# A change to a kernel

A Trainium2 kernel in Tile. Each change is traced through the code before it is run; then its result is given, and at the end why.

## The inputs

From the reference program:

~~~python
kernel_name = 'mk_macaron_d1_jaxref_r8_e16eb8'
_drawn_inputs = setup_inputs
def setup_inputs(seed: int=0):
    np.random.seed(seed)
    _w = jnp.asarray
    def _L0_attn_setup():
        import jax, jax.numpy as jnp
        import numpy as np
        B, S, E, H, G = (2, 256, 256, 16, 4)
        D = E // H
        key = jax.random.key(seed)
        ks = jax.random.split(key, 7)
        scale = 1.0 / np.sqrt(E)
        x = jax.random.normal(ks[0], (B, S, E), dtype=jnp.float32)
        Wq = jax.random.normal(ks[1], (H, E, D), dtype=jnp.float32) * scale
        bq = jax.random.normal(ks[2], (H, D), dtype=jnp.float32) * 0.02
        Wk = jax.random.normal(ks[3], (G, E, D), dtype=jnp.float32) * scale
        bk = jax.random.normal(ks[4], (G, D), dtype=jnp.float32) * 0.02
        Wv = jax.random.normal(ks[5], (G, E, D), dtype=jnp.float32) * scale
        bv = jax.random.normal(ks[6], (G, D), dtype=jnp.float32) * 0.02
        return {'x': x, 'Wq': Wq, 'bq': bq, 'Wk': Wk, 'bk': bk, 'Wv': Wv, 'bv': bv}
    _L0_attn_in = _L0_attn_setup()
    def _L0_ffn_setup():
        import jax, jax.numpy as jnp
        import numpy as np
        D_MODEL = 256
        D_EXPERT = 1024
        EPS = 1e-08
        def ternary_quant(w):
            scale = jnp.mean(jnp.abs(w)) + EPS
            q = jnp.clip(jnp.round(w / scale), -1.0, 1.0) * scale
            return w + jax.lax.stop_gradient(q - w)
        key = jax.random.key(seed)
        k_x, k_up, k_gate, k_down = jax.random.split(key, 4)
        std_in = 1.0 / np.sqrt(D_MODEL)
        std_exp = 1.0 / np.sqrt(D_EXPERT)
        return {'x': jax.random.normal(k_x, (4, 256, D_MODEL), dtype=jnp.float32), 'W_up': jax.random.normal(k_up, (D_EXPERT, D_MODEL), dtype=jnp.float32) * std_in, 'W_gate': jax.random.normal(k_gate, (D_EXPERT, D_MODEL), dtype=jnp.float32) * std_in, 'W_down': jax.random.normal(k_down, (D_MODEL, D_EXPERT), dtype=jnp.float32) * std_exp}
    _L0_ffn_in = _L0_ffn_setup()
    _d = {'L0_attn_x': _L0_attn_in['x'], 'L0_attn_Wq': _L0_attn_in['Wq'], 'L0_attn_bq': _L0_attn_in['bq'], 'L0_attn_Wk': _L0_attn_in['Wk'], 'L0_attn_bk': _L0_attn_in['bk'], 'L0_attn_Wv': _L0_attn_in['Wv'], 'L0_attn_bv': _L0_attn_in['bv'], 'L0_ffn_W_up': _L0_ffn_in['W_up'], 'L0_ffn_W_gate': _L0_ffn_in['W_gate'], 'L0_ffn_W_down': _L0_ffn_in['W_down']}
    _x0 = _d['L0_attn_x']
    _d['L0_attn_x'] = jax.random.normal(jax.random.fold_in(jax.random.key(seed), 1), (16, 256, 256), dtype=_x0.dtype)
    del _x0
    return _d
def setup_inputs(seed=0):
    import zlib
    import numpy as np
    out = dict(_drawn_inputs(seed))
    spreads = {}
    factors = {'L0_attn_bq': 8.0, 'L0_attn_bk': 8.0}
    for name, (base, spread) in spreads.items():
        noise = np.random.default_rng([zlib.crc32(name.encode()), seed]).standard_normal(out[name].shape)
        drawn = base * np.exp(spread * noise) if base else spread * noise
        out[name] = jnp.asarray(drawn.astype(out[name].dtype))
    for name, factor in factors.items():
        out[name] = (out[name] * factor).astype(out[name].dtype)
    return out
~~~

## The kernel

This version passes the check below.

~~~python
from contextlib import ExitStack
import concourse.bass as bass
import concourse.tile as tile
from concourse import mybir
from concourse.masks import make_identity
from concourse._compat import with_exitstack
F32 = mybir.dt.float32
F16 = mybir.dt.float16
BF16 = mybir.dt.bfloat16
I32 = mybir.dt.int32
AF = mybir.ActivationFunctionType
ALU = mybir.AluOpType
AX = mybir.AxisListType
PSUM = bass.MemoryType.PSUM
DRAM = bass.MemoryType.DRAM
P = 128
LN_EPS = 1e-5
TERNARY_EPS = 1e-8
MASK = 61440.0
QTOP = 2.0**12
MROW = 2.0**15
WTOP = 2.0**14
ENG_U = "vvvv"
ENG_G = "vapa"
ENG_D = "aaaa"
NUF = "000000"
NWF = "404000"
AHEAD = 6
SILU = 4
LAG_NORM = 7.0
DOWN_AT = 3
DOWN_GAP = 2
LAG_DOWN = 3.0
NACT = 2
NCUT = 4
PINF = 0
NW4 = 0
PRE = 0
USUM = 1
GSUM = 0
PING = 0
HPU = 0
GFIRST = 0
PINF1 = 0
TDA = 1
PINK = 1
KM = 2
KV = 12
PINA = 0
PINM = 1
PINT = 0
NWARM = 12
NWARM2 = 0
NWARM3 = 0
GCUT = 0
NACT0 = 2
EARLY_F = 3
EARLY_A = 2
LAG_LOAD0 = 12.0
LAG_ROWS0 = 5.0
HP_PARTS = 1000
HP_CAUSAL = 0
HP_NORM = 0
HP_FFN = 0
C1 = 1
C2 = 4
C3 = 5
TD = 6
DR = 6
DS = 2
PM = 9
LAG_NORM0 = 10.0
DOWN_AT0 = 5
DOWN_GAP0 = 1
GU = 1
QKV_LEAD = 11
LAG_ANORM = 6.0
LAG_LOAD = 12.0
GAP_PEAK = 1.0
PEAKS = 2
LAG_PARTS = 1.5
LAG_ROWS = 4.0
G1 = 1
G2 = 1
G3 = 1
GAP_EXP = 1.0
LAG_MAX = 5.0
LAG_PROB = 3.0
PACE = 1.2
PACE_START = 10.0
NORM = 1024.0
@with_exitstack
def macaron_kernel(
    ctx: ExitStack,
    tc: tile.TileContext,
    x: bass.AP,
    w_upT: bass.AP,
    w_gateT: bass.AP,
    w_downT: bass.AP,
    w_qkv: bass.AP,
    b_qkv: bass.AP,
    out: bass.AP,
):
    nc = tc.nc
    B, S, E = x.shape
    F = w_upT.shape[1]
    G, D = 4, 16
    H = E // D
    EC, FC = E // P, F // P
    TT = 512 // P
    NSB = B * S // 512
    NP = 4
    KP = NP * D
    KR = KP + 32
    U = S // 4
    PLAIN, EVEN, ODD = range(3)
    scale = 1.0 / D**0.5
    assert S == 2 * P and H * D == E
    x_t = x.rearrange("(n s) (t p) e -> n p (s t) e", s=2, t=2)
    out_t = out.rearrange("(n s) (t p) e -> n p (s t) e", s=2, t=2)
    const = ctx.enter_context(tc.tile_pool(name="const", bufs=1))
    small = ctx.enter_context(tc.tile_pool(name="small", bufs=4))
    psum = ctx.enter_context(tc.tile_pool(name="psum", bufs=8, space=PSUM))
    def bank(shape, name, dtype=F32):
        t = psum.tile([P, 2048 // mybir.dt.size(dtype)], dtype, tag="ps", name=name)
        n = 1
        for d in shape[1:]:
            n *= d
        v = t[: shape[0], :n]
        if len(shape) == 3:
            v = v.rearrange("p (a b) -> p a b", a=shape[1])
        elif len(shape) == 4:
            v = v.rearrange("p (a b c) -> p a b c", a=shape[1], b=shape[2])
        return v
    xs = [const.tile([P, TT, E], F32, tag=f"x{n}", name=f"x{n}") for n in range(NSB)]
    tu = const.tile([P, EC, F], F16, tag="tu", name="tu")
    tg = const.tile([P, EC, F], F16, tag="tg", name="tg")
    td = const.tile([P, FC, E], F16, tag="td", name="td")
    bqkv = const.tile([P, 3], F32, tag="bqkv", name="bqkv")
    wparts = const.tile([P, 2, EC, 3 * P], F16, tag="wparts", name="wparts")
    unscale = const.tile([P, 3], F32, tag="unscale", name="unscale")
    exp_scale = const.tile([P, 1], F32, tag="exp_scale", name="exp_scale")
    fp = ctx.enter_context(tc.tile_pool(name="fp", bufs=3))
    ap_ = ctx.enter_context(tc.tile_pool(name="ap", bufs=2))
    NBUF = 3
    NVAL = 3
    raw = [const.tile([P, H * S // 2], F32, tag=f"Qs{i}", name=f"Qs{i}") for i in range(NBUF)]
    wu = raw[0].rearrange("p (c f) -> p c f", c=EC)
    wg = raw[1].rearrange("p (c f) -> p c f", c=EC)
    wd = raw[2].rearrange("p (c e) -> p c e", c=FC)
    QS = [r.bitcast(F16).rearrange("p (t h q) -> p t h q", t=2, h=H) for r in raw]
    wqkv = ap_.tile([P, 3, 512], F32, tag="pT", name="wqkv", bufs=3)[:, :EC, : 3 * P]
    def load_x(n):
        nc.sync.dma_start(xs[n], x_t[n])
    load_x(0)
    for w, w_t in ((wu, w_upT), (wg, w_gateT)):
        for i in range(NCUT if w is wu or GCUT else 1):
            nn = NCUT if w is wu or GCUT else 1
            cut = slice(i * F // nn, (i + 1) * F // nn)
            nc.sync.dma_start(w[:, :, cut], w_t.rearrange("(c p) f -> p c f", p=P)[:, :, cut])
    load_x(1)
    nc.sync.dma_start(wd, w_downT.rearrange("(c p) e -> p c e", p=P))
    def load_rest():
        nc.sync.dma_start(wqkv, w_qkv.rearrange("(c p) f -> p c f", p=P))
        nc.sync.dma_start(bqkv, b_qkv)
        for n in range(2, NSB):
            load_x(n)
    ident = const.tile([P, P], F32, tag="ident", name="ident")
    make_identity(nc, ident)
    identh = const.tile([P, P], F16, tag="identh", name="identh")
    nc.vector.tensor_copy(identh, ident)
    ones = const.tile([P, P], F32, tag="ones", name="ones")
    nc.vector.memset(ones, 1.0)
    neg_half = const.tile([P, TT], F32, tag="neg_half", name="neg_half")
    nc.vector.memset(neg_half, -0.5)
    def warm(n, name):
        if n:
            pw = bank([P, P], f"warm_{name}")
            for _ in range(n):
                nc.tensor.matmul(pw, ones, ones, start=True, stop=True)
    warm(NWARM, "start")
    def pin(yes, ins):
        if yes:
            tc.keep_in_program_order(ins)
    box = {}
    lnp = ctx.enter_context(tc.tile_pool(name="lnp", bufs=2))
    hp = ctx.enter_context(tc.tile_pool(name="hp", bufs=2))
    dram = ctx.enter_context(tc.tile_pool(name="dram", bufs=2, space=DRAM))
    Ks = [const.tile([KR + 3, G, 3, S], F16, tag=f"ks{i}", name=f"ks{i}") for i in range(NBUF)]
    VT = [const.tile([P, TT, G, 32], F32, tag=f"vt{i}", name=f"vt{i}") for i in range(NVAL)]
    def constant_rows():
        c = ap_.tile([P, 2, 1536], F16, tag="pT", name="constant_rows", bufs=3)
        k, v = c[:, 0, : 3 * S], c[:, 1, :P]
        nc.gpsimd.memset(k[KP:KR], 0.0)
        ku = k[KP:KR].rearrange("p (v u k) -> p v u k", v=3, k=U)
        for which, base in ((EVEN, 0), (ODD, 32)):
            nc.gpsimd.affine_select(
                out=ku[:, which], in_=ku[:, which], pattern=[[0, S // U], [-1, U]],
                compare_op=ALU.is_ge, fill=-MASK, base=base, channel_multiplier=1,
            )
        nc.gpsimd.memset(k[KR : KR + 3], -MROW)
        nc.gpsimd.memset(v[KP:KR], 0.0)
        vj = v[KP:KR].rearrange("p (j b) -> p j b", b=4)
        nc.gpsimd.affine_select(
            out=vj, in_=vj, pattern=[[1, 32], [0, 4]], compare_op=ALU.not_equal,
            fill=MASK, base=0, channel_multiplier=-1,
        )
        for to in Ks:
            nc.sync.dma_start(
                to[KP : KR + 3].rearrange("p g v k -> p g (v k)"),
                k[KP : KR + 3].unsqueeze(1).to_broadcast([KR + 3 - KP, G, 3 * S]),
            )
        box["queries"] = v
    def constant_values():
        for v in VT:
            nc.gpsimd.memset(v, 0.0)
            nc.gpsimd.memset(v[:, :, :, D : D + 1], 1.0)
    def constant_queries():
        for to in QS:
            nc.sync.dma_start(
                to[KP:KR].rearrange("p t h q -> p (t h) q"),
                box["queries"][KP:KR].unsqueeze(1).to_broadcast([32, 2 * H, P]),
            )
    def ternary_sums(w, name):
        if name == "d":
            cuts = [(w[:, : FC // 2], 1), (w[:, FC // 2 :], 1)]
        elif name == "u" or GCUT:
            fq = F // NCUT
            cuts = [(w[:, :, i * fq : (i + 1) * fq], 0 if i % 2 == 0 and not USUM else 1) for i in range(NCUT - 1)]
            h = fq // 2
            cuts += [(w[:, :, (NCUT - 1) * fq : (NCUT - 1) * fq + h], 0), (w[:, :, (NCUT - 1) * fq + h :], 1)]
        else:
            cuts = [(w[:, : EC // 2], GSUM), (w[:, EC // 2 :], 1)]
        part = small.tile([P, len(cuts)], F32, tag="part", name=f"part_{name}")
        for i, (piece, on_scalar) in enumerate(cuts):
            if on_scalar:
                junk = fp.tile([P] + list(piece.shape[1:]), F16, tag="th", name=f"junk_{name}_{i}")
                nc.scalar.activation(junk, piece, AF.Abs, accum_out=part[:, i : i + 1])
            else:
                pin(PING and name == "g", nc.vector.tensor_reduce(
                    part[:, i : i + 1], piece, AX.XY, ALU.add, apply_absolute_value=True
                ))
        return part
    def ternary_scale(w, name, part):
        n = w.shape[1] * w.shape[2]
        allsum = bank([P, part.shape[1]], f"allsum_{name}")
        nc.tensor.matmul(allsum, ones, part, start=True, stop=True)
        tot = small.tile([P, 1], F32, tag="tot", name=f"tot_{name}")
        nc.vector.tensor_reduce(tot, allsum, AX.X, ALU.add)
        s = const.tile([P, 1], F32, tag=f"s_{name}", name=f"s_{name}")
        nc.vector.tensor_scalar(s, tot, 1.0 / (P * n), TERNARY_EPS, ALU.mult, ALU.add)
        hi = small.tile([P, 1], F32, tag="hi", name=f"hi_{name}")
        nc.vector.tensor_scalar(hi, s, 0.5, None, ALU.mult)
        lo = small.tile([P, 1], F32, tag="lo", name=f"lo_{name}")
        nc.vector.tensor_scalar(lo, s, -0.5, None, ALU.mult)
        return s, hi, lo
    def ternary_piece(wi, ti, hi, lo, name):
        engine = {"u": ENG_U, "g": ENG_G, "d": ENG_D}[name[0]][int(name[1])]
        dn = fp.tile([P] + list(wi.shape[1:]), BF16, tag="tmp", name=f"dn_{name}")
        if engine == "a":
            nc.scalar.activation(dn, wi, AF.Relu, bias=lo, scale=-1.0)
            nc.scalar.activation(dn, dn, AF.Sign)
        else:
            by = nc.gpsimd if engine == "p" else nc.vector
            pin(PINT and engine == "v", by.tensor_scalar(dn, wi, lo, None, ALU.is_lt))
        nc.vector.scalar_tensor_tensor(ti, wi, hi, dn, ALU.is_gt, ALU.subtract)
    def norm_stages(n, name, factor, finish, early=False):
        xn = lnp.tile([P, TT, E], F32, tag="xn", name=f"xn_{name}", bufs=1)
        mv = small.tile([P, TT, nc.vector.BN_AGGR_DIM], F32, tag="mv", name=f"mv_{name}")
        rstd = small.tile([P, TT], F32, tag="rstd", name=f"rstd_{name}")
        def stats():
            st = small.tile([P, TT, nc.vector.BN_STATS_DIM], F32, tag="st", name=f"st_{name}")
            for t in range(TT):
                pin(PINA if name[0] == "a" else PINF1 if name in ("f0_1", "f0_2") else PINF if name[:2] == "f0" else 0, nc.vector.bn_stats(st[:, t, :], xs[n][:, t, :]))
            for t in range(TT):
                nc.vector.bn_aggr(mv[:, t, :], st[:, t, :])
            ve = small.tile([P, TT], F32, tag="ve", name=f"ve_{name}")
            nc.vector.tensor_scalar(
                ve, mv[:, :, 1], LN_EPS, 1.0 / (factor * factor), ALU.add, ALU.mult
            )
            nc.gpsimd.tensor_tensor(rstd, ve, neg_half, ALU.pow)
        def normalize():
            on_scalar = 2 if name in ("first", "second") else NACT0 if early else NACT
            shift = small.tile([P, TT], F32, tag="shift", name=f"shift_{name}")
            nc.vector.scalar_tensor_tensor(shift, mv[:, :, 0], -1.0, rstd, ALU.mult, ALU.mult)
            for t in range(TT):
                if t < on_scalar:
                    nc.scalar.activation(
                        xn[:, t, :], xs[n][:, t, :], AF.Identity,
                        bias=shift[:, t : t + 1], scale=rstd[:, t : t + 1],
                    )
                else:
                    nc.vector.tensor_scalar(
                        xn[:, t, :], xs[n][:, t, :], mv[:, t, 0:1], rstd[:, t : t + 1],
                        ALU.subtract, ALU.mult,
                    )
        return [stats, normalize] + [lambda f=f: f(xn) for f in finish]
    def ffn_norm(n, name, tag="xT", early=False):
        parts = lnp.tile([P, 2, EC, TT, P], F16, tag="xparts", name=f"xparts_{name}")
        xT = lnp.tile([P, 2 * EC * TT, P], F16, tag=tag, name=f"xT_{name}", bufs=2 if tag == "xT" else 1)
        def high(xn):
            nc.scalar.copy(parts[:, 0].rearrange("p c t e -> p t c e"), xn.rearrange("p t (c e) -> p t c e", c=EC))
        def low(xn):
            nc.gpsimd.tensor_tensor(
                parts[:, 1].rearrange("p c t e -> p t c e"),
                xn.rearrange("p t (c e) -> p t c e", c=EC),
                parts[:, 0].rearrange("p c t e -> p t c e"), ALU.subtract,
            )
            nc.sync.dma_start(xT, parts.rearrange("p a c t e -> p (a c t e)"), transpose=True)
        view = xT.rearrange("p (a c t) q -> p a c (t q)", a=2, c=EC)
        return view, norm_stages(n, name, NORM, [high, low], early)
    def early_norm(n, name):
        xT = lnp.tile([P, 2 * EC * TT, P], F16, tag="xT", name=f"xT_{name}")
        view = xT.rearrange("p (a c t) q -> p a c (t q)", a=2, c=EC)
        def transposed(xn):
            for c in range(EC):
                pt = bank([P, TT, P], f"xt_{name}_{c}")
                for t in range(TT):
                    nc.tensor.transpose(pt[:, t, :], xn[:, t, c * P : (c + 1) * P], ident)
                p2 = pt.rearrange("p t q -> p (t q)")
                nc.scalar.copy(view[:, 0, c, :], p2)
                nc.vector.tensor_tensor(view[:, 1, c, :], p2, view[:, 0, c, :], ALU.subtract)
        return view, norm_stages(n, name, NORM, [transposed])
    waiting = []
    def later(k, fn):
        waiting.append([k, fn])
    def urgent(yes, fn):
        if not yes:
            return fn
        def wrapped(*args):
            with tc.high_priority(yes):
                fn(*args)
        return wrapped
    def tick():
        nonlocal waiting
        due = []
        keep = []
        for w in waiting:
            w[0] -= 1
            (due if w[0] <= 0 else keep).append(w)
        waiting = keep
        for w in due:
            w[1]()
    def stagger(stages, gaps=None):
        at = 0
        for i, s in enumerate(stages):
            if i == 0:
                s()
            else:
                at += gaps[i - 1] if gaps else 1
                later(at, s)
    scales = {}
    ffn_ready = {}
    def ffn_prepare(key):
        n, p = key
        if key == order[1]:
            view, stages = early_norm(n, "second")
        else:
            view, stages = ffn_norm(n, f"f{p}_{n}", early=p == 0 and n < EARLY_F)
        ffn_ready[key] = view
        return stages
    hidden = {}
    half_done = {}
    def products(key, f, w, acc):
        for c in range(EC):
            for a in range(2):
                nc.tensor.matmul(
                    acc, w[:, c, f * P : (f + 1) * P], ffn_ready[key][:, a, c, :],
                    start=(c == 0 and a == 0), stop=(c == EC - 1 and a == 1),
                )
    def ffn_up(key, f):
        name = f"{key[1]}_{key[0]}_{f}"
        if key == order[0] and f < 6:
            warm(int(NUF[f]), f"u{f}")
        up = bank([P, 512], f"u_{name}")
        products(key, f, tu, up)
        half_done[key, f] = up
    def ffn_unit(key, f):
        n, p = key
        name = f"{p}_{n}_{f}"
        if f == 0:
            hidden[key] = hp.tile([P, FC, 2, 512], F16, tag="hT", name=f"hT_{p}_{n}")
        hT = hidden[key]
        if (key, f) not in half_done:
            ffn_up(key, f)
        up = half_done.pop((key, f))
        gate = bank([P, 512], f"g_{name}")
        if key == order[0] and f < 6:
            warm(int(NWF[f]), f"g{f}")
        products(key, f, tg, gate)
        th = fp.tile([P, 512], F32, tag="th", name=f"th_{name}")
        h = fp.tile([P, 512], F32, tag="h", name=f"h_{name}")
        if key in order[:SILU]:
            nc.scalar.activation(th, up, AF.Silu, scale=scales["one_u"])
            nc.vector.scalar_tensor_tensor(h, gate, scales["per_u"], th, ALU.mult, ALU.mult)
        else:
            nc.scalar.activation(th, up, AF.Tanh, scale=scales["half_u"])
            tmp = fp.tile([P, 512], F32, tag="tmp", name=f"tmp_{name}")
            nc.vector.scalar_tensor_tensor(tmp, th, 1.0, up, ALU.add, ALU.mult)
            nc.vector.scalar_tensor_tensor(
                h, gate, 0.25 / (NORM * NORM), tmp, ALU.mult, ALU.mult
            )
        def split():
            nc.scalar.copy(hT[:, f, 0, :], h)
            nc.gpsimd.tensor_tensor(hT[:, f, 1, :], h, hT[:, f, 0, :], ALU.subtract)
        later(1, urgent(HP_FFN, split))
    def ffn_down(key, t):
        n, p = key
        hT = hidden[key]
        acc = bank([P, E], f"d_{p}_{n}_{t}")
        for f in range(FC):
            for a in range(2):
                nc.tensor.matmul(
                    acc, hT[:, f, a, t * P : (t + 1) * P], td[:, f, :],
                    start=(f == 0 and a == 0), stop=(f == FC - 1 and a == 1),
                )
        xt = xs[n][:, t, :]
        nc.vector.scalar_tensor_tensor(xt, acc, scales["out"], xt, ALU.mult, ALU.add)
        if p == 1:
            nc.sync.dma_start(out_t[n][:, t, :], xt)
    made = {}
    def attention_prepare(n):
        view, stages = ffn_norm(n, f"a_{n}", "xTa", n < EARLY_A)
        made[n] = {"xT": view}
        return stages
    def project(n, j):
        xT = made[n]["xT"]
        ps = bank([P, 512], f"qkv_{n}_{j}")
        terms = [(a, b, c) for a, b in ((0, 0), (0, 1), (1, 0)) for c in range(EC)]
        for i, (a, b, c) in enumerate(terms):
            nc.tensor.matmul(
                ps, wparts[:, a, c, j * P : (j + 1) * P], xT[:, b, c, :],
                start=(i == 0), stop=(i == len(terms) - 1),
            )
        rows = P if j < 2 else G * D
        full = ap_.tile([P, 512], F32, tag="full", name=f"full_{n}_{j}")
        sp = ap_.tile([P, 2, 512], F16, tag="sp", name=f"sp_{n}_{j}")
        if j < 2:
            to = full.rearrange("p (t j b) -> p t j b", t=TT, b=4)
            src = ps.rearrange("p (t b j) -> p t j b", t=TT, b=4)
        else:
            to, src = full, ps
        nc.scalar.activation(
            to, src, AF.Identity, bias=bqkv[:, j : j + 1], scale=unscale[:, j : j + 1]
        )
        if j == 2:
            made[n]["full"] = full
            dr = dram.tile([KP, G, 512], F16, tag="kd", name=f"kd_{n}")
            made[n]["kd"] = dr
        else:
            dr = dram.tile([KP, H // 2, 512], F16, tag=f"qd{j}", name=f"qd{j}_{n}")
            made[n][f"qd{j}"] = dr
        high = sp[:, 0].rearrange("p (t j b) -> p t j b", t=TT, b=4) if j < 2 else sp[:, 0]
        nc.vector.tensor_scalar(
            high[:rows], src[:rows], unscale[:rows, j : j + 1], bqkv[:rows, j : j + 1], ALU.mult, ALU.add
        )
        def last():
            nc.gpsimd.tensor_tensor(sp[:rows, 1, :], full[:rows], sp[:rows, 0, :], ALU.subtract)
            v = dr.rearrange("(r d) h t -> (d h) r t", r=NP)
            src = sp[:rows]
            if j < 2:
                nc.sync.dma_start(v[:, 0:2], src)
                nc.sync.dma_start(v[:, 2:4], src)
            else:
                for r in range(2):
                    nc.sync.dma_start(
                        v[:, 2 * r : 2 * r + 2], src[:, r : r + 1, :].to_broadcast([rows, 2, 512])
                    )
        later(1, last)
    def values(n):
        vT = made[n]["full"]
        pv = bank([P, TT, G, D], f"v_{n}")
        for t in range(TT):
            nc.tensor.transpose(
                pv[:, t].rearrange("p g d -> p (g d)"),
                vT[G * D :, t * P : (t + 1) * P], ident[G * D :, G * D :],
            )
        nc.vector.tensor_copy(VT[n % NVAL][:, :, :, 0:D], pv)
    def load(q):
        n, s = divmod(q, 2)
        Qs, k = QS[q % NBUF], Ks[q % NBUF][0:KP]
        made[n][s] = Qs
        for j in range(2):
            for t in range(2):
                nc.sync.dma_start(
                    Qs[0:KP, t, j * H // 2 : (j + 1) * H // 2, :],
                    made[n][f"qd{j}"][:, :, s * S + t * P : s * S + (t + 1) * P],
                )
        src = made[n]["kd"][:, :, s * S : (s + 1) * S]
        for which in range(3):
            nc.sync.dma_start(k[:, :, which, :], src)
    peaks = {}
    def peak(q, u):
        n, s = divmod(q, 2)
        Qs = made[n][s].rearrange("p t h (j b) -> p t (h j) b", b=4)
        if u == 0:
            peaks[q] = small.tile([P, 10, 8], F32, tag="tops", name=f"tops_{q}", bufs=2)
        sc = bank([P, 8, U], f"s_{q}_{u}")
        k = Ks[q % NBUF][0:KR]
        def scores(at, g, b):
            c, odd = divmod(b, 2)
            for which, first, n in ((PLAIN, 0, c), (ODD if odd else EVEN, c, 1)):
                if n:
                    nc.tensor.matmul(
                        sc[:, at : at + n, :], Qs[0:KR, b // 4, g * P : (g + 1) * P, b % 4],
                        k[:, g, which, first * U : (first + n) * U], start=True, stop=True,
                    )
                at += n
        if u < 8:
            g, odd = divmod(u, 2)
            scores(0, g, 6 + odd)
            scores(4, g, 4 + odd)
            scores(7, g, odd)
        else:
            for i in range(4):
                scores(2 * i, 2 * (u - 8) + i // 2, 2 + i % 2)
        nc.vector.tensor_reduce(peaks[q][:, u, :], sc, AX.X, ALU.max)
    def peak_parts(q):
        tops = peaks.pop(q)
        pm = bank([P, 2, G * 8], f"peak_{q}")
        pk = pm[:, 0].rearrange("p (t g b) -> p t g b", t=2, g=G)
        each = tops[:, 0:8, :].rearrange("p (g e) k -> p g e k", g=G)
        pairs = tops[:, 8:10, :].rearrange("p a (g e k) -> p (a g) e k", g=2, e=2)
        nc.vector.tensor_reduce(pk[:, 1, :, 2:4], each[:, :, :, 0:4], AX.X, ALU.max)
        nc.vector.tensor_reduce(pk[:, 1, :, 0:2], each[:, :, :, 4:7], AX.X, ALU.max)
        nc.vector.tensor_reduce(pk[:, 0, :, 2:4], pairs, AX.X, ALU.max)
        nc.vector.tensor_reduce(pk[:, 0, :, 0:2], each[:, :, :, 7:8], AX.X, ALU.max)
        r = pm[:, 1]
        parts4 = small.tile([P, 3, 2 * G, 4], F16, tag="pparts", name=f"pparts_{q}")
        parts = parts4.rearrange("p a c b -> p a (c b)")
        p2 = pm[:, 0]
        nc.vector.tensor_scalar(parts[:, 0], p2, 1.0 / MROW, None, ALU.mult)
        nc.vector.scalar_tensor_tensor(r, p2, 1.0 / MROW, parts[:, 0], ALU.mult, ALU.subtract)
        nc.vector.tensor_copy(parts[:, 1], r)
        nc.vector.tensor_tensor(parts[:, 2], r, parts[:, 1], ALU.subtract)
        peaks[q] = parts4
    def peak_rows(q):
        n, s = divmod(q, 2)
        parts = peaks.pop(q)
        pt = bank([6 * G, 4, P], f"pt_{q}", F16)
        for b in range(4):
            nc.tensor.transpose(pt[:, b, :], parts[:, :, :, b].rearrange("p a c -> p (a c)"), identh)
        rows = small.tile([6 * G, 4 * P], F16, tag="prows", name=f"prows_{q}", bufs=1)
        nc.scalar.copy(rows.rearrange("c (p b) -> c p b", b=4), pt.rearrange("c b p -> c p b"))
        nc.scalar.dma_start(
            made[n][s][KR : KR + 3].rearrange("a t (g h) q -> a (t g) (h q)", g=G), rows
        )
    probs = {}
    def exponents(q, g):
        n, s = divmod(q, 2)
        Qs, ks = made[n][s], Ks[q % NBUF]
        pT = ap_.tile([P, 3, 512], F32, tag="pT", name=f"pT_{q}_{g}", bufs=3)
        probs[q, g] = pT
        every = slice(0, KR + 3)
        for u in range(3):
            sc = bank([P, 512], f"st_{q}_{g}_{u}")
            if u < 2:
                keys, mov = ks[every, g, PLAIN, 0:P], Qs[every, u, 4 * g : 4 * g + 4, :]
            else:
                keys, mov = ks[every, g, PLAIN, P:], Qs[every, 1, 4 * g : 4 * g + 4, :]
            nc.tensor.matmul(sc, keys, mov, start=True, stop=True)
            nc.scalar.activation(
                pT[:, u, :].rearrange("p (h b j) -> p h b j", h=4, b=4),
                sc.rearrange("p (h j b) -> p h b j", h=4, b=4), AF.Exp, scale=exp_scale,
            )
        def causal():
            for u in (0, 2):
                v = pT[:, u, :].rearrange("p (h t) -> p h t", h=4)
                nc.gpsimd.affine_select(
                    out=v, in_=v, pattern=[[0, 4], [1, P]], compare_op=ALU.is_ge,
                    fill=0.0, base=0, channel_multiplier=-1,
                )
        later(1, urgent(HP_CAUSAL, causal))
    sums = {}
    def weighted(q, gp):
        n, s = divmod(q, 2)
        v = VT[n % NVAL]
        groups = (2 * gp, 2 * gp + 1)
        pT = [probs.pop((q, g)) for g in groups]
        o = [bank([P, S], f"o_{q}_{g}") for g in groups]
        first = True
        for half in range(2):
            for i2, g in enumerate(groups):
                for i in range(4):
                    at = o[i2][32 * i : 32 * i + 32]
                    moving = pT[i2][:, 2 * half : 2, i * P : (i + 1) * P] if half == 0 else pT[i2][:, 2, i * P : (i + 1) * P]
                    pin(not first, nc.tensor.matmul(
                        at[:, half * P :], v[:, 2 * s + half, g, :], moving,
                        start=half == 0, stop=half == 1, tile_position=(0, 32 * i),
                    ))
                    first = False
        for i2, g in enumerate(groups):
            oT = ap_.tile([P, S], F32, tag="oT", name=f"oT_{q}_{g}", bufs=3)
            nc.scalar.copy(oT, o[i2])
            sums[q, g] = oT
    def attended(q, gp):
        n, s = divmod(q, 2)
        ot = bank([P, 2, 2 * P], f"ot_{q}_{gp}").rearrange("p b (h d) -> p b h d", d=32)
        for gg in range(2):
            oT = sums.pop((q, 2 * gp + gg))
            for b in range(2):
                nc.tensor.transpose(
                    ot[:, b, 4 * gg : 4 * gg + 4, :].rearrange("p h d -> p (h d)"),
                    oT[:, b * P : (b + 1) * P], ident,
                )
        rs = small.tile([P, 2, 8, 1], F32, tag="rs", name=f"rs_{q}_{gp}")
        nc.vector.reciprocal(rs, ot[:, :, :, D : D + 1])
        att = ap_.tile([P, 2, 8, D], F32, tag="att", name=f"att_{q}_{gp}")
        nc.vector.tensor_tensor(att, ot[:, :, :, 0:D], rs.to_broadcast([P, 2, 8, D]), ALU.mult)
        xt = xs[n][:, 2 * s : 2 * s + 2, gp * P : (gp + 1) * P]
        def residual():
            nc.gpsimd.tensor_tensor(xt, xt, att.rearrange("p b h d -> p b (h d)"), ALU.add)
        later(1, residual)
    issued = {}
    clock = 0.0
    class Step:
        def __init__(self, cost, fn, name=None, after=()):
            self.cost, self.fn, self.name, self.after = cost, fn, name, after
        def possible(self):
            return all(e in issued for e, _ in self.after)
        def early(self):
            return max([issued[e] + lag - clock for e, lag in self.after], default=0.0)
    def issue(step):
        nonlocal clock
        step.fn()
        clock += step.cost
        if step.name is not None:
            issued[step.name] = clock
        tick()
    order = [(n, 0) for n in range(AHEAD)]
    for n in range(NSB):
        order.append((n, 1))
        if n + AHEAD < NSB:
            order.append((n + AHEAD, 0))
    def ffn_chain():
        steps = []
        for i, key in enumerate(order):
            mine = [
                Step(1.73, lambda key=key, f=f: ffn_unit(key, f), ("unit", key, f),
                     [(("norm", key), LAG_NORM)] if f == 0 else [])
                for f in range(FC)
            ]
            steps += mine
        for i, key in enumerate(order):
            n, p = key
            at = 8 * (i + 1) + 4 * i
            for t in range(TT):
                down_at, down_gap = (DOWN_AT, DOWN_GAP) if i else (DOWN_AT0, DOWN_GAP0)
                steps.insert(
                    min(at + (down_at + down_gap * t if i + 1 < len(order) else t), len(steps)),
                    Step(1.75, lambda t=t, k=key: ffn_down(k, t), ("down", n, p, t),
                         [(("unit", key, FC - 1), LAG_DOWN)]),
                )
        return steps
    def prepares():
        steps = []
        for i, key in enumerate(order[1:]):
            n, p = key
            def go(key=key, i=i):
                if i == 0:
                    with tc.high_priority():
                        for stage in ffn_prepare(key):
                            stage()
                    issued["norm", key] = clock
                    return
                stages = [urgent(HP_NORM, x) for x in ffn_prepare(key)]
                stagger(stages + [lambda: issued.setdefault(("norm", key), clock)], [G1, G2, G3, 1])
            need = [(("unit", order[i], 1 if i else GU), 0.0)]
            if p == 1:
                need.append((("attended", 2 * n + 1, 1), 0.5))
            steps.append(Step(0.0, go, None, need))
        return steps
    def qkv_chain():
        steps = []
        for n in range(NSB):
            def norm(n=n):
                stages = attention_prepare(n)
                stagger(stages + [lambda: issued.setdefault(("anorm", n), clock)], [G1, G2, G3, 1])
            need = [(("down", n, 0, TT - 1), 1.0)]
            if n > 1:
                need.append((("load", 2 * n - 3), 0.0))
            if n >= NVAL:
                need.append((("weighted", 2 * (n - NVAL) + 1, 1), 0.0))
            at = 8 * n - QKV_LEAD
            if at >= 0:
                need.append((("exponents", at // 4, at % 4), 0.0))
            steps.append(Step(0.0, norm, None, need))
            for j in (2, 0, 1):
                steps.append(Step(
                    1.3, lambda j=j, n=n: project(n, j), ("project", n, j), [(("anorm", n), LAG_NORM if n else LAG_NORM0)]
                ))
            steps.append(Step(0.2, lambda n=n: values(n), ("values", n), [(("project", n, 2), 2.0)]))
        return steps
    def load_chain():
        steps = []
        for q in range(2 * NSB):
            need = [(("project", q // 2, 1), 3.0)]
            if q >= NBUF:
                need.append((("exponents", q - NBUF, 3), 0.0))
            steps.append(Step(0.0, lambda q=q: load(q), ("load", q), need))
        return steps
    def peak_chain():
        steps = []
        for q in range(2 * NSB):
            for u in range(0, 10, PEAKS):
                need = [(("peak", q, u - PEAKS), GAP_PEAK)] if u else [(("load", q), LAG_LOAD if q else LAG_LOAD0)]
                if q >= 2 and u == 0:
                    need.append((("exponents", q - 2, 3), 0.0))
                def some(q=q, u=u):
                    for i in range(PEAKS):
                        peak(q, u + i)
                steps.append(Step(0.23 * PEAKS, some, ("peak", q, u), need))
            steps.append(Step(
                0.0, lambda q=q: urgent(HP_PARTS, peak_parts)(q), ("parts", q), [(("peak", q, 10 - PEAKS), LAG_PARTS)]
            ))
            steps.append(Step(0.22, lambda q=q: peak_rows(q), ("rows", q), [(("parts", q), LAG_ROWS if q else LAG_ROWS0)]))
        return steps
    def sequence_chain():
        steps = []
        for q in range(2 * NSB):
            e = [
                Step(0.66, lambda q=q, g=g: exponents(q, g), ("exponents", q, g),
                     [(("exponents", q, g - 1), GAP_EXP)] if g else
                     [(("rows", q), LAG_MAX), (("values", q // 2), 0.0)])
                for g in range(4)
            ]
            w = [
                Step(1.64, lambda q=q, gp=gp: weighted(q, gp), ("weighted", q, gp),
                     [(("exponents", q, 2 * gp + 1), LAG_PROB)])
                for gp in range(2)
            ]
            a = [
                Step(0.43, lambda q=q, h=h: attended(q, h), ("attended", q, h),
                     [(("weighted", q, h), 1.2)])
                for h in range(2)
            ]
            steps.append([e[0], e[1], e[2], w[0], e[3], a[0], w[1], a[1]])
        flat = []
        for q, mine in enumerate(steps):
            flat += mine
        for q in range(1, 2 * NSB):
            i = 8 * q
            flat[i - 2 : i + 1] = [flat[i], flat[i - 2], flat[i - 1]]
        return flat
    def run(f, chains):
        tf = sum(s.cost for s in f) - 40.0
        ta = sum(s.cost for c in chains for s in c)
        df = da = 0.0
        while f or any(chains):
            ready = [c for c in chains if c and c[0].possible()]
            due = [c for c in ready if c[0].early() <= 0.0]
            if due and da / ta <= (df - PACE_START) / tf * PACE:
                da += due[0][0].cost
                issue(due[0].pop(0))
            elif f and f[0].possible() and f[0].early() <= 0.0:
                df += f[0].cost
                issue(f.pop(0))
            else:
                if f and f[0].possible():
                    ready.append(f)
                if due:
                    best = due[0]
                elif ready:
                    best = min(ready, key=lambda c: c[0].early())
                else:
                    assert waiting, "no step can be issued"
                    tick()
                    continue
                if best is f:
                    df += best[0].cost
                else:
                    da += best[0].cost
                issue(best.pop(0))
    view, stages = early_norm(0, "first")
    ffn_ready[order[0]] = view
    issued["norm", order[0]] = -99.0
    with tc.high_priority():
        stages[0]()
        stages[1]()
    with (tc.high_priority() if HPU else ExitStack()):
        su, hi_u, lo_u = ternary_scale(wu, "u", ternary_sums(wu, "u"))
        ternary_piece(wu[:, :, : 2 * P], tu[:, :, : 2 * P], hi_u, lo_u, "u0")
    half_u = const.tile([P, 1], F32, tag="half_u", name="half_u")
    nc.vector.tensor_scalar(half_u, su, 0.5 / NORM, None, ALU.mult)
    scales["half_u"] = half_u
    one_u = const.tile([P, 1], F32, tag="one_u", name="one_u")
    nc.vector.tensor_scalar(one_u, su, 1.0 / NORM, None, ALU.mult)
    scales["one_u"] = one_u
    per_u = const.tile([P, 1], F32, tag="per_u", name="per_u")
    nc.vector.tensor_scalar(per_u, su, 2.0 * NORM, None, ALU.mult)
    nc.vector.reciprocal(per_u, per_u)
    scales["per_u"] = per_u
    if GFIRST:
        part_g = ternary_sums(wg, "g")
    warm(NWARM2, "first")
    stages[2]()
    warm(NWARM3, "second")
    if not GFIRST:
        part_g = ternary_sums(wg, "g")
    for i in range(PRE):
        ffn_up(order[0], i)
    warm(NW4, "third")
    sg, hi_g, lo_g = ternary_scale(wg, "g", part_g)
    def ternary_columns(i):
        cut = slice(i * 2 * P, (i + 1) * 2 * P)
        if i:
            ternary_piece(wu[:, :, cut], tu[:, :, cut], hi_u, lo_u, f"u{i}")
        ternary_piece(wg[:, :, cut], tg[:, :, cut], hi_g, lo_g, f"g{i}")
    def ternary_down_sums():
        box["part_d"] = ternary_sums(wd, "d")
    def ternary_down():
        sd, hi_d, lo_d = ternary_scale(wd, "d", box["part_d"])
        scales["cut_d"] = hi_d, lo_d
        so = const.tile([P, 1], F32, tag="so", name="so")
        nc.vector.tensor_tensor(so, su, sg, ALU.mult)
        nc.vector.tensor_tensor(so, so, sd, ALU.mult)
        scales["out"] = so
    def ternary_rows(i):
        cut = slice(2 * i, 2 * i + 2)
        ternary_piece(wd[:, cut], td[:, cut], *scales["cut_d"], f"d{i}")
    columns = ((0, E), (E, E + G * D), (E + G * D, E + 2 * G * D))
    def projections_most():
        most = small.tile([P, 5], F32, tag="most", name="most")
        nc.gpsimd.memset(most[:, 4:5], 0.0)
        for i, (lo, hi) in enumerate(columns):
            ins = nc.vector.tensor_reduce(
                most[:, i : i + 1], wqkv[:, :, lo:hi], AX.XY, ALU.max, apply_absolute_value=True
            )
            pin(PINM, ins)
        pin(PINM, nc.vector.tensor_reduce(
            most[:, 3:4], bqkv[:, 0:2], AX.X, ALU.max, apply_absolute_value=True
        ))
        pin(PINM, nc.vector.tensor_reduce(
            most[: G * D, 4:5], bqkv[: G * D, 2:3], AX.X, ALU.max, apply_absolute_value=True
        ))
        box["most"] = most
    def projections_top():
        mt = bank([5, P], "mt")
        nc.tensor.transpose(mt, box["most"], ident)
        top = small.tile([5, 1], F32, tag="top", name="top")
        nc.vector.tensor_reduce(top, mt, AX.X, ALU.max)
        diag = small.tile([5, 5], F32, tag="diag", name="diag")
        nc.vector.tensor_scalar(diag, ident[0:5, 0:5], top, None, ALU.mult)
        box["diag"] = diag
    def projections_split():
        every = bank([P, 5], "every")
        nc.tensor.matmul(every, ones[0:5, :], box["diag"], start=True, stop=True)
        power = small.tile([P, 5], F32, tag="power", name="power")
        nc.vector.tensor_scalar(power[:, 0:3], every[:, 0:3], 2.0**-100, None, ALU.max)
        nc.vector.tensor_copy(power[:, 3:5], every[:, 3:5])
        nc.vector.scalar_tensor_tensor(
            power[:, 3:5], power[:, 0:2], float(E), power[:, 3:5], ALU.mult, ALU.add
        )
        nc.vector.tensor_scalar(power[:, 3:5], power[:, 3:5], 2.0**-40, None, ALU.max)
        bits = small.tile([P, 5], I32, tag="bits", name="bits")
        nc.gpsimd.memset(bits, 0x7F800000)
        nc.vector.tensor_tensor(power.bitcast(I32), power.bitcast(I32), bits, ALU.bitwise_and)
        up = small.tile([P, 5], F32, tag="up", name="up")
        nc.vector.reciprocal(up, power)
        nc.vector.tensor_scalar(up[:, 0:3], up[:, 0:3], WTOP, None, ALU.mult)
        nc.vector.tensor_scalar(up[:, 3:5], up[:, 3:5], QTOP, None, ALU.mult)
        for i, (lo, hi) in enumerate(columns):
            w = wqkv[:, :, lo:hi]
            nc.scalar.activation(w, w, AF.Identity, scale=up[:, i : i + 1])
        nc.vector.tensor_copy(wparts[:, 0], wqkv)
        nc.gpsimd.tensor_tensor(wparts[:, 1], wqkv, wparts[:, 0], ALU.subtract)
        down = 1.0 / (WTOP * NORM)
        keys, values = slice(0, G * D), slice(G * D, 2 * G * D)
        for j in range(2):
            nc.vector.scalar_tensor_tensor(
                unscale[:, j : j + 1], power[:, 0:1], down, up[:, 3:4], ALU.mult, ALU.mult
            )
        nc.vector.scalar_tensor_tensor(
            unscale[keys, 2:3], power[keys, 1:2], down, up[keys, 4:5], ALU.mult, ALU.mult
        )
        nc.vector.tensor_scalar(unscale[values, 2:3], power[values, 2:3], down, None, ALU.mult)
        nc.vector.tensor_scalar(bqkv[:, 0:2], bqkv[:, 0:2], up[:, 3:4], None, ALU.mult)
        nc.vector.tensor_scalar(bqkv[keys, 2:3], bqkv[keys, 2:3], up[keys, 4:5], None, ALU.mult)
        nc.vector.scalar_tensor_tensor(
            exp_scale, power[:, 3:4], scale / (QTOP * QTOP), power[:, 4:5], ALU.mult, ALU.mult
        )
    ternary_columns(0)
    load_rest()
    f = ffn_chain()
    for at, fn in (
        (16, constant_queries), (PM + 11, projections_split), (KM, constant_rows), (KV, constant_values), (PM + 7, projections_top), (PM, projections_most),
        (DR + 3 * DS, lambda: ternary_rows(3)), (DR + 2 * DS, lambda: ternary_rows(2)),
        (DR + DS, lambda: ternary_rows(1)), (DR, lambda: ternary_rows(0)), (TD, ternary_down), (TDA, ternary_down_sums),
        (C3, lambda: ternary_columns(3)), (C2, lambda: ternary_columns(2)), (C1, lambda: ternary_columns(1)),
    ):
        f.insert(at, Step(0.0, fn))
    run(f, [prepares(), load_chain(), sequence_chain(), peak_chain(), qkv_chain()])
    while waiting:
        tick()
def kernel(
    L0_attn_x, L0_attn_Wq, L0_attn_bq, L0_attn_Wk, L0_attn_bk, L0_attn_Wv, L0_attn_bv,
    L0_ffn_W_up, L0_ffn_W_gate, L0_ffn_W_down,
):
    import numpy as np
    import concourse.bacc as bacc
    from concourse.bass_utils import run_bass_kernel_spmd
    x, wq, bq, wk, bk, wv, bv, w_up, w_gate, w_down = (
        np.asarray(a)
        for a in (
            L0_attn_x, L0_attn_Wq, L0_attn_bq, L0_attn_Wk, L0_attn_bk, L0_attn_Wv, L0_attn_bv,
            L0_ffn_W_up, L0_ffn_W_gate, L0_ffn_W_down,
        )
    )
    H, E, D = wq.shape
    G = wk.shape[0]
    q = wq.reshape(2, H // 2, E, D).transpose(2, 0, 3, 1)
    k = wk.transpose(1, 2, 0)
    v = wv.transpose(1, 0, 2)
    w_qkv = np.concatenate([q.reshape(E, -1), k.reshape(E, -1), v.reshape(E, -1)], axis=1)
    b_q = bq.reshape(2, H // 2, D).transpose(0, 2, 1)
    b_qkv = np.concatenate([b_q.reshape(-1), bk.T.reshape(-1), bv.reshape(-1)]).reshape(3, -1).T
    given = {
        "x": x, "w_upT": w_up.T, "w_gateT": w_gate.T, "w_downT": w_down.T,
        "w_qkv": w_qkv, "b_qkv": b_qkv,
    }
    nc = bacc.Bacc("TRN2", target_bir_lowering=False, num_devices=1)
    arrays, args = {}, []
    for name, a in given.items():
        a = np.ascontiguousarray(a)
        arrays[f"in_{name}"] = a
        args.append(
            nc.dram_tensor(f"in_{name}", a.shape, mybir.dt.from_np(a.dtype), kind="ExternalInput").ap()
        )
    args.append(nc.dram_tensor("out_0", x.shape, F32, kind="ExternalOutput").ap())
    with tile.TileContext(nc, schedule_with_timeline_sim=True) as tc:
        macaron_kernel(tc, *args)
    r = run_bass_kernel_spmd(nc, [arrays], core_ids=[0])
    return r.results[0]["out_0"]
~~~

## The check

Each version is built for the chip and then run in the instruction-level simulator with its race detector on. The run must end, and the outputs must be finite and agree with the reference within bounds. A version can fail by a data race, a semaphore race, a deadlock, NaN or inf, wrong values, a read of memory that it has not written, or a refusal by the build. The simulator fills memory that was never written with NaN and refuses most reads of bytes that still belong to an earlier tile. Tile gives a tile its slot at its first write; tiles of one tag take their slots in the order in which the code first writes them, while other ready work may be reordered; a deadlock over slots is found when the kernel is built. The race detector takes semaphore waits and drains, with what follows from them, as order. Queue order serves between TensorE's matmuls and transposes, except in the row-tile case below; on another engine it does not order a compute instruction's write after an earlier compute instruction's read, whatever the distance. It also counts as data races, when nothing orders them, two engines on one PSUM bank and 32-partition quadrant, reads included; two matmuls from different row tiles of one tiling mode into one bank and quadrant; and two Pool instructions in which different Q7 cores both read or both write the same 16 partitions, the cores being counted from each operand's start partition. A wait on an engine's compute instruction covers its earlier compute instructions. Most reads of SBUF or PSUM bytes last written under another tensor's name are refused, padding included.

## Change 1, to the kernel above

~~~diff
--- before.py
+++ after.py
@@ -113,6 +113,7 @@
     KP = NP * D
     KR = KP + 32
     U = S // 4
+    DS = D + 2
     PLAIN, EVEN, ODD = range(3)
     scale = 1.0 / D**0.5
     assert S == 2 * P and H * D == E
@@ -599,9 +600,10 @@
         for gg in range(2):
             oT = sums.pop((q, 2 * gp + gg))
             for b in range(2):
-                nc.tensor.transpose(
-                    ot[:, b, 4 * gg : 4 * gg + 4, :].rearrange("p h d -> p (h d)"),
-                    oT[:, b * P : (b + 1) * P], ident,
+                nc.tensor.matmul(
+                    ot[:, b, 4 * gg : 4 * gg + 4, 0:DS], oT[:, b * P : (b + 1) * P],
+                    ident.rearrange("p (h d) -> p h d", d=32)[:, :, 0:DS],
+                    start=True, stop=True, is_transpose=True,
                 )
         rs = small.tile([P, 2, 8, 1], F32, tag="rs", name=f"rs_{q}_{gp}")
         nc.vector.reciprocal(rs, ot[:, :, :, D : D + 1])
~~~

### Trace

1. The diff, hunk by hunk.
 - Hunk 1 adds `DS = D + 2` inside `macaron_kernel`. With D = 16 it is 18. It is a Python local.
 - Hunk 2, in `attended`, replaces four `nc.tensor.transpose` calls per step with `nc.tensor.matmul(..., is_transpose=True)`. The moving operand becomes `ident` viewed as [128, 4, 32] and cut to 0:DS. The PSUM output is `ot[:, b, 4*gg:4*gg+4, 0:DS]`. Touched: bank `ot`, `oT` and `ident`. No tag or semaphore changes.

2. Shapes of the new matmul. The stationary operand is `oT[:, b*P:(b+1)*P]`, [128, 128]. The moving operand is 4 × 18 = 72 columns and the output is [128, 4, 18] fp32. Output column (h, d) takes identity column 32h + d, so it is row 32h + d of `oT`, as before. `ot` is P × 512 fp32, one bank. The Trainium skill's pairing hazard concerns transposes of 1- or 2-byte elements; this one is fp32, so the stepped output keeps its addresses. Whether the builder's transpose form accepts a cut identity is not in the printed lines.

3. Does any reader need columns 18 to 31 of `ot`? `nc.vector.reciprocal(rs, ot[:, :, :, D : D + 1])` reads column 16, and `ot[:, :, :, 0:D]` reads 0 to 15. Both lie within 0:18. All (b, gg) pairs are written before them: b = 0, 1 and heads 0–3, 4–7. The bits cause no stale sum, since each call has `start=True` and the regions are disjoint with no accumulation between them. This closes on the two vector reads.

4. Is the name `DS` used elsewhere? The module has `DR = 6` and `DS = 2`. The end of `macaron_kernel` has `(DR + 3 * DS, lambda: ternary_rows(3)), (DR + 2 * DS, lambda: ternary_rows(2))` and `(DR + DS, lambda: ternary_rows(1)), (DR, lambda: ternary_rows(0))`. These stand in the same function as the new assignment, so they now read 18. The insert positions were 12, 10, 8, 6; they become 60, 42, 24, 6.

5. Where do the readers of `td` sit in `f`? `ffn_chain` first lays out 8 units per key. For i = 0, `at` = 8 with `DOWN_AT0 = 5`, `DOWN_GAP0 = 1`, so the four downs of `order[0]` go to 13, 14, 15, 16.
 Inserts then run in the listed order:
 - at 16: downs 13, 14, 15, 17
 - at 20: no change
 - at KM = 2: 14, 15, 16, 18
 - at KV = 12: 15, 16, 17, 19
 - at PM + 7 = 16: 15, 17, 18, 20
 - at PM = 9: 16, 18, 19, 21
 - rows 3 at 60 and rows 2 at 42: no change
 - rows 1 at 24: behind the down at 21
 - rows 0 at 6: ahead of all downs.
 The remaining inserts (6, 1, 5, 4, 1) shift everything concerned without changing this order. With the old value 2, rows 1, 2 and 3 went in at 8, 10 and 12, before the downs.

6. Can `run` reorder them? `f` is consumed only from its head: `issue(f.pop(0))`, or through `best.pop(0)`. `ffn_down` of `order[0]` is therefore traced after `ternary_rows(0)` and before rows 1, 2, 3. Its `after` names only the unit f = 7, not the weight rows.

7. What does that first down read? `ffn_down` loops f = 0 to 7 and reads `td[:, f, :]`. `ternary_rows(0)` wrote `td[:, 0:2]`. Chunks 2 to 7 are written only by `ternary_rows(1..3)`: 2:4, 4:6, 6:8. At f = 2, the moving operand has never been written. `td` is a `const` tile with its own tag and no other writer, so nothing fills it under another name. Tile takes dependencies from the traced order, so the later row writes wait for these reads rather than preceding them.

8. Do the other users of the first down hold? `scales["out"]` comes from `ternary_down`, inserted at TD = 6 after rows 0 was inserted at 6, so it precedes rows 0, and `cut_d` exists there. This closes. The fault remains the data in `td`.

9. Consequence. The matmul at f = 2 reads memory that holds only the NaN fill. The accumulation `acc` then carries it into `xs[0]` through the residual, and from there toward `out`.

10. Ranking. The read of unwritten `td` chunks is certain on every schedule and comes in the first FFN, long before any `attended` step runs the altered transpose. NaN in `xs` is its follow-on. A builder objection to the cut identity is only possible. The forecast is failure by a read of never-written memory, with NaN as the visible consequence.

Verdict before the run: it reads memory that it has not written, or goes out of bounds (chance of passing: 2 in 100).

### Result

The version read memory that it had not written, or went out of bounds.

~~~text
RuntimeError: Attempt to read data for sbuf tensor td_74 (id: 16) accessed memory that's uninitialized
~~~

## Trying a fix

Steps 4 to 7 found it: the local `DS` of 18 hides the module's 2, so `ternary_rows(1)` to `ternary_rows(3)` are traced after a down that reads `td`, the tensor `td_74` names. The width must leave that name alone; `D + 2` written in place does so.

~~~diff
--- before.py
+++ after.py
@@ -114,5 +114,4 @@
     KR = KP + 32
     U = S // 4
-    DS = D + 2
     PLAIN, EVEN, ODD = range(3)
     scale = 1.0 / D**0.5
@@ -602,6 +601,6 @@
             for b in range(2):
                 nc.tensor.matmul(
-                    ot[:, b, 4 * gg : 4 * gg + 4, 0:DS], oT[:, b * P : (b + 1) * P],
-                    ident.rearrange("p (h d) -> p h d", d=32)[:, :, 0:DS],
+                    ot[:, b, 4 * gg : 4 * gg + 4, 0 : D + 2], oT[:, b * P : (b + 1) * P],
+                    ident.rearrange("p (h d) -> p h d", d=32)[:, :, 0 : D + 2],
                     start=True, stop=True, is_transpose=True,
                 )
~~~

The insert positions return to 12, 10, 8 and 6, so all rows of `td` are written before the first down. The transposes still write 18 columns per head, and the readers need 17. The remaining risk is the `is_transpose=True` call with a cut identity of 72 columns: the build may have accepted it already, since the message came from a read, but its values in the simulator have not been seen. That is the smaller weight. Chance of passing: 82 in 100.

The patched version stopped with an error in the simulator.

~~~text
ValueError: I-1739: in transpose mode, the moving operand (rhs / identity) has 72 elements per partition, fewer than its 128 partitions. The simulator supports that only with bfloat16 data and 128 partitions in it and in out, the one case measured on a chip; otherwise give it as many elements per partition as partitions
~~~

### A second try, on top of the first

The read of unwritten `td` did not return, so the first fault is gone and one that it hid now shows. The 72 in the message is the moving operand in `attended`: `ident` viewed as 4 heads of 32 and cut to `D + 2` = 18 columns each, 4 × 18. The 128 is its partitions. The flag `is_transpose=True`, which change 1 wrote beside the cut, asks for transpose mode, where the message wants as many elements as partitions; its exception needs bfloat16, while `oT` and `ident` are F32. A repair that keeps these F32 operands whole can widen the moving operand to 128, which undoes the cut, or leave transpose mode. An ordinary matmul against the cut identity gives the same rows of `oT` and keeps the 18 columns, so only the flag goes. The other transposes use full identities or square slices.

~~~diff
--- before.py
+++ after.py
@@ -603,5 +603,5 @@
                     ot[:, b, 4 * gg : 4 * gg + 4, 0 : D + 2], oT[:, b * P : (b + 1) * P],
                     ident.rearrange("p (h d) -> p h d", d=32)[:, :, 0 : D + 2],
-                    start=True, stop=True, is_transpose=True,
+                    start=True, stop=True,
                 )
         rs = small.tile([P, 2, 8, 1], F32, tag="rs", name=f"rs_{q}_{gp}")
~~~

Without the flag the call is an ordinary fp32 matmul, as in `weighted`, with 72 output columns in one bank and `start=True` on disjoint columns. Every product is with 1 or 0, so a nonfinite row of `oT` would now spread; but all 128 rows come from zeroed `VT` padding and finite exponents. A further hidden refusal is possible but unlikely. Chance of passing: 88 in 100.

The patched version passed the check.

The last run confirms that both faults are gone; the patched version was not run on a chip. The patch cures them: the rows of `td` are traced before their readers, and the 18-column write stays. It gives up transpose mode. In the last forecast, "all 128 rows come from zeroed `VT` padding and finite exponents" is incomplete: projected values and the 1.0 column weigh in too. Renaming the module's spacing constant would also have mended the first fault.

## Why change 1 failed

Python makes a name assigned anywhere in a function, with no `nonlocal` or `global` declaration there, local to that function, and Tile takes its dependencies from the traced order. Before the change, the name was not bound in `macaron_kernel`, so the insert list found the module's 2 and every row of `td` was traced before its first reader. The check refuses most reads of memory never written, this matmul's read of `td` among them.

The `attended` hunk held a second fault. In transpose mode the simulator wants as many moving elements per partition as partitions, outside one bfloat16 case. Before the change, `nc.tensor.transpose` was given the whole identity. The hunk need not go with the local name: its width can be written in place, and an ordinary matmul has no such demand.

A chip would be harmed by the first fault: by the code the matmul would take whatever SBUF held as its moving operand, and the sum would go into the residual of `xs[0]`. That was not run. For the second, the message names only a bfloat16 case as measured on a chip, so what a chip does with the float32 call is open.

The trace in hindsight. Step 4 decided the first fault by finding the second use of `DS`; steps 5 to 7 carry it to the read, and their positions recount. Step 10 is false in "with NaN as the visible consequence": what showed was a RuntimeError refusing the read. Step 9 is false in the same way where it carries NaN through `acc` into `xs[0]`: the run ended before that. Step 2 rightly left open whether the cut identity is accepted, but it asked this of the builder. Step 10's "only possible" objection was real: it came from the simulator, once the first fault no longer hid it. The patched version passed with the cut kept and transpose mode dropped.

To carry over. When a change adds a local name to a function, search the whole function for that name: where it shadows a module constant, here a step-spacing constant in an insert list, uses far from the edited lines read the new value, so recompute the resulting order of writers and readers. Then test the edited call itself, since the first fault can hide its refusal.
